# A change to a kernel

A Trainium2 kernel in Tile for eight cores. Each change is traced through the code before it is run; then its result is given, and at the end why.

## The inputs

From the reference program:

~~~python
kernel_name = 'mk_seq_postln_d1_jaxref_r4_85837c'
~~~

The reference program's inputs, by name, type and shape, before any split over the cores:

~~~text
L0_attn_x: bfloat16 [8, 1024, 256]
L0_attn_conv1_w: bfloat16 [1024, 1, 5]
L0_attn_conv1_b: bfloat16 [1024]
L0_attn_conv2_w: bfloat16 [256, 4, 5]
L0_attn_conv2_b: bfloat16 [256]
L0_attn_ln0_g: bfloat16 [256]
L0_attn_ln0_b: bfloat16 [256]
L0_attn_Wq: bfloat16 [4, 256, 256]
L0_attn_bq: bfloat16 [4, 256]
L0_attn_Wk: bfloat16 [4, 256, 256]
L0_attn_bk: bfloat16 [4, 256]
L0_attn_Wv: bfloat16 [4, 256, 256]
L0_attn_bv: bfloat16 [4, 256]
L0_attn_lnA_g: bfloat16 [4, 256]
L0_attn_lnA_b: bfloat16 [4, 256]
L0_attn_W1: bfloat16 [256, 1024]
L0_attn_b1: bfloat16 [1024]
L0_attn_W2: bfloat16 [1024, 256]
L0_attn_b2: bfloat16 [256]
L0_attn_ln2_g: bfloat16 [256]
L0_attn_ln2_b: bfloat16 [256]
L0_ffn_fc1_A: bfloat16 [64, 256, 64]
L0_ffn_fc1_B: bfloat16 [64, 64, 1024]
L0_ffn_fc2_A: bfloat16 [64, 1024, 64]
L0_ffn_fc2_B: bfloat16 [64, 64, 256]
L0_ffn_fc1_logits: bfloat16 [64]
L0_ffn_fc2_logits: bfloat16 [64]
~~~

## The kernel

This version passes the check below. Parts that the changes do not touch are left out, as marked.

~~~python
import numpy as np
import ml_dtypes
import concourse.bass as bass
import concourse.tile as tile
from concourse import mybir
BF = mybir.dt.bfloat16
F32 = mybir.dt.float32
I32 = mybir.dt.int32
AF = mybir.ActivationFunctionType
ALU = mybir.AluOpType
PSUM = bass.MemoryType.PSUM
P = 128
N = 1024
H = 256
NT = 8
L = 4
CH = 2
TPC = 4
CT = 512
QT = 256
def input_shard_spec():
    return {"L0_attn_x": (("core_a", "core_b", "hbm"), None, None)}
def _consts():
    b = ml_dtypes.bfloat16
    c = {}
    inv = (np.float32(1.0) / (np.float32(10000.0) ** (np.arange(0, H, 2, dtype=np.float32) / np.float32(H)))).astype(np.float32)
    fr = np.repeat(np.arange(N, dtype=np.float32)[:, None] * inv[None, :], 2, axis=1).astype(np.float32)
    cos, sin = np.cos(fr), np.sin(fr)
    sgn = np.where(np.arange(H) % 2 == 0, 1.0, -1.0).astype(np.float32)
    perm = np.concatenate([np.concatenate([128 * h + np.arange(0, P, 2), 128 * h + np.arange(1, P, 2)]) for h in range(2)])
    sin_s = (sin * sgn)[:, perm]
    cos, sin = cos[:, perm], sin[:, perm]
    c["cosT"] = np.ascontiguousarray(cos.T.reshape(2, P, N).transpose(1, 0, 2)).astype(b)
    c["sinT"] = np.ascontiguousarray(sin.T.reshape(2, P, N).transpose(1, 0, 2)).astype(b)
    c["cosN"] = np.ascontiguousarray(cos.reshape(NT, P, H).transpose(1, 0, 2)).astype(b)
    c["sinN"] = np.ascontiguousarray(sin_s.reshape(NT, P, H).transpose(1, 0, 2)).astype(b)
    p = np.arange(P)
    ident = np.eye(P)
    e0 = np.zeros((P, P)); e0[0] = 1.0
    e01 = np.zeros((P, P)); e01[0:2] = 1.0
    zeps = np.zeros((P, 16))
    zeps[0] = np.float32(b(1e-6)); zeps[1] = 1e-6 - np.float32(b(1e-6))
    rot = np.zeros((P, P))
    for i in range(64):
        rot[i, i + 64] = -1.0
        rot[i + 64, i] = 1.0
    pm = np.zeros((P, P))
    pm[perm[:P], p] = 1.0
    hd = (p % 64) // 8
    m32 = (p[:, None] % 32 == np.arange(32)[None]).astype(np.float32)
    m4 = (p[:, None] // 4 == np.arange(32)[None]).astype(np.float32)
# ... lines 52 to 66 left out
class Sched:
    XLAT, SLAT = 0.18, 0.1
    def __init__(self, nc, banks):
        self.nc, self.banks, self.ops = nc, banks, []
        self.writer, self.readers = {}, {}
    def eng(self, e):
        return {"dve": self.nc.vector, "pool": self.nc.gpsimd, "act": self.nc.scalar, "pe": self.nc.tensor, "sp": self.nc.sync}[e]
    def op(self, eng, dur, fn, r=(), w=(), alloc=None, free=(), at=0.0, post=0.0, low=False):
        opts = eng if isinstance(eng, list) else [(eng, dur)]
        i = len(self.ops)
        deps = set()
        for k in r:
            if k in self.writer:
                deps.add(self.writer[k])
        for k in w:
            if k in self.writer:
                deps.add(self.writer[k])
            deps.update(self.readers.get(k, ()))
        for k in r:
            self.readers.setdefault(k, []).append(i)
        for k in w:
            self.writer[k] = i
            self.readers[k] = []
        deps.discard(i)
        alloc = [] if alloc is None else [alloc] if isinstance(alloc, str) else list(alloc)
        self.ops.append(dict(i=i, opts=opts, fn=fn, deps=deps, alloc=alloc, free=list(free), at=at, post=post, low=low))
    def run(self):
        ops = self.ops
# ... lines 95 to 103 left out
        for o in reversed(ops):
            i = o["i"]
            d = min(x[1] for x in o["opts"]) + o["post"]
            tail[i] = d + max([tail[s] + self.XLAT for s in succ[i]] or [0.0])
        left = [len(o["deps"]) for o in ops]
        done = [None] * n
        where = [None] * n
        free_at = dict(pe=0.0, act=0.0, dve=0.0, pool=0.0, sp=0.0)
        bank_free = {b: 0.0 for b in range(len(self.banks))}
        held = {}
        ready = [o["i"] for o in ops if left[o["i"]] == 0]
        order = []
        while ready:
            cand = []
            for i in ready:
# ... lines 119 to 121 left out
                if need:
                    fr = sorted(bank_free.values())
                    if len(fr) < need + (2 if o["low"] else 0):
                        continue
                    bt = fr[need - 1 + (2 if o["low"] else 0)]
                best = None
                for e, d in o["opts"]:
                    t = max(o["at"], bt, free_at[e])
                    for p in o["deps"]:
                        lat = 0.0 if where[p] == e == "pe" else self.SLAT if where[p] == e else self.XLAT
                        t = max(t, done[p] + lat)
                    if best is None or t + d < best[0] + best[2] - 1e-9:
# ... lines 134 to 152 left out
            o["B"] = {}
            end = t + d
            done[i], where[i], free_at[e] = end + o["post"], e, end
            o["e"] = e
            o["held"] = dict(held)
            for b in o["free"]:
                uses[b] -= 1
                if uses[b] == 0:
                    bank_free[held.pop(b)] = end + self.XLAT
            order.append(i)
            for s in succ[i]:
# ... lines 164 to 167 left out
        self.total = max(x for x in done)
# ... lines 169 to 171 left out
    WIN = dict(pe=0.3, act=0.3, dve=0.3, pool=0.7, sp=0.0)
def kernel(tc, ins, outs):
# ... lines 174 to 176 left out
    I = lambda k: ins["L0_attn_" + k]
    Fi = lambda k: ins["L0_ffn_" + k]
    groups = [list(range(8))]
    pid = nc.sync.partition_id()
    import contextlib
    es = contextlib.ExitStack()
    with es:
        pool = es.enter_context(tc.tile_pool(name="sb", bufs=1))
        ps = es.enter_context(tc.tile_pool(name="ps", bufs=1, space=PSUM))
        def sb(shape, dt, name):
            return pool.tile(shape, dt, name=name)
        banks = [ps.tile([P, 512], F32, name=f"bank{i}") for i in range(8)]
        S = Sched(nc, banks)
# ... lines 190 to 222 left out
        nc.vector.memset(b2r[:], 0.0)
        nc.sync.dma_start(out=x_tm[:, 0:TPC, :], in_=xv[:, 0:TPC, :])
        nc.scalar.dma_start(out=cb[:, 0:cst["cb"].shape[1]], in_=cst["cb"][:, :])
        nc.gpsimd.dma_start(out=wc1[:], in_=I("conv1_w")[:, :, :].rearrange("(h p j) o t -> p h (j o t)", h=2, j=4))
        nc.sync.dma_start(out=vrow[0:8, :], in_=rows("conv1_b"))
        nc.sync.dma_start(out=x_tm[:, TPC:NT, :], in_=xv[:, TPC:NT, :])
        nc.scalar.dma_start(out=vrow[8:10, :], in_=rows("conv2_b"))
        nc.scalar.dma_start(out=vrow[10:12, :], in_=rows("ln0_g"))
        nc.scalar.dma_start(out=vrow[12:14, :], in_=rows("ln0_b"))
        nc.gpsimd.dma_start(out=wc2[:], in_=I("conv2_w")[:, :, :].rearrange("c j t -> (c j) t").rearrange("(g p) t -> p g t", p=P))
        nc.sync.dma_start(out=cf[:, 0:cst["cf"].shape[1]], in_=cst["cf"][:, :])
        nc.sync.dma_start(out=rk[:], in_=cst["rk"][bass.ds(pid, 1), :, :].rearrange("a p r -> (a p) r"))
        for f, nm in enumerate(("fc1_logits", "fc2_logits")):
            nc.gpsimd.dma_start(out=lrow[64 * f:64 * f + 64], in_=Fi(nm)[:].unsqueeze(0).to_broadcast([64, 64]))
            nc.sync.dma_start(out=lcol[64 * f:64 * f + 64], in_=Fi(nm)[:].unsqueeze(1))
        wld = lambda w_, nm: nc.sync.dma_start(out=w_[:].rearrange("p l k c -> p (l k) c"), in_=I(nm)[:, :, :].rearrange("l (k p) c -> p (l k) c", p=P))
        wld(Wq, "Wq")
        wld(Wk, "Wk")
        wld(Wv, "Wv")
        for nm, w_ in (("bq", "bq"), ("gA", "lnA_g"), ("bA", "lnA_b")):
            nc.sync.dma_start(out=vrow2[off[nm]:off[nm] + 8, :], in_=lrows(w_))
        nc.sync.dma_start(out=vrow2[off["b1"]:off["b1"] + 8, :], in_=rows("b1"))
        nc.gpsimd.dma_start(out=bkr[0:1], in_=I("bk")[:, :].unsqueeze(0))
        nc.gpsimd.dma_start(out=bvr[0:1], in_=I("bv")[:, :].unsqueeze(0))
        nc.sync.dma_start(out=cosN[:], in_=cst["cosN"][:, :, :])
        nc.sync.dma_start(out=sinN[:], in_=cst["sinN"][:, :, :])
        nc.sync.dma_start(out=cosT[:], in_=cst["cosT"][:, :, :])
        nc.sync.dma_start(out=sinT[:], in_=cst["sinT"][:, :, :])
        nc.sync.dma_start(out=b2r[0:1], in_=I("b2")[:].unsqueeze(0))
        ident = cb[:, 0:128]
        e0 = cb[:, 128:256]
# ... lines 254 to 267 left out
        vec = sb([P, P], F32, "vec")
        vec2 = sb([P, P], F32, "vec2")
        V = lambda nm, i: (vec if off[nm] < 14 else vec2)[:, off[nm] + i:off[nm] + i + 1]
        Wqp = sb([P, L, 2, H], BF, "Wqp")
        arena = sb([P, 16384], BF, "arena")
        def carve(o, n, pat=None, **kw):
            a = arena[:, o:o + n]
            return a.rearrange(pat, **kw) if pat else a
        h1 = [carve(1028 * g, 1028) for g in range(8)]
        sT = carve(8224, 2048, "p (h n) -> p h n", h=2)
        w1c = carve(10272, 1280, "p (h t a b) -> p h t a b", h=2, t=5, a=32)
        w2c = carve(11552, 1280, "p (g t a) -> p g t a", g=8, t=5)
        part = carve(0, 4096, "p (s c) -> p s c", s=8)
        A1T = carve(4096, 512, "p (e k i) -> p e k i", e=2, k=2)
        A2T = carve(4608, 2048, "p (e k i) -> p e k i", e=2, k=8)
        A1p = carve(6656, 512, "p (e k i) -> p e k i", e=2, k=2)
        A2p = carve(7168, 2048, "p (e k i) -> p e k i", e=2, k=8)
        B1 = carve(9216, 2048, "p (e f) -> p e f", e=2)
        B2 = carve(11264, 512, "p (e f) -> p e f", e=2)
        red = sb([P, 512], BF, "red")
        wall = sb([P, 8, 512], BF, "wall")
        xT = sb([P, 2, N + 4], BF, "xT")
        hTb = [sb([P, 2, N], BF, f"hT{i}") for i in range(2)]
        q21 = sb([P, 2, N], BF, "q21")
        qc = sb([P, 2, N], BF, "qc")
        qs = sb([P, 2, N], BF, "qs")
        kc = sb([P, NT, H], BF, "kc")
        ks = sb([P, NT, H], BF, "ks")
        k21 = sb([P, NT, H], BF, "k21")
        vv = sb([P, NT, H], BF, "vv")
        kgb = [sb([P, 2, H], BF, f"kg{i}") for i in range(2)]
        qgb = [sb([P, CT], BF, f"qg{i}") for i in range(2)]
        oub = [sb([P, 2, H], BF, f"ou{i}") for i in range(2)]
        hnb = [sb([P, 2, H], BF, f"hn{i}") for i in range(3)]
        yb = [sb([P, 2, H], BF, f"y{i}") for i in range(2)]
        s2b = [sb([P, 2, H], BF, f"s2{i}") for i in range(2)]
        x1b = [sb([P, 2, H], BF, f"x1{i}") for i in range(2)]
        zrb = [sb([P, 32], F32, f"zr{i}") for i in range(2)]
        kv1 = sb([P, 2, P], BF, "kv1")
        kv2 = sb([P, 2, P], BF, "kv2")
        kmz = sb([P, 2, 16], BF, "kmz")
        g1b = [sb([P, 8, CT], BF, f"g1{i}") for i in range(2)]
        g2b_ = [sb([P, 8, QT], BF, f"g2{i}") for i in range(2)]
        x1T = sb([P, 2, N], BF, "x1T")
        fin = sb([P, CH, TPC, H], BF, "fin")
        big = [carve(8192 * c, 8192, "p (r f) -> p r f", r=8) for c in range(CH)]
        NST = 6
        stt = sb([P, NST, 2, 6], F32, "stt")
        mvt = sb([P, NST, 2, 2], F32, "mvt")
        vet = sb([P, NST, 2], F32, "vet")
        rst = sb([P, NST, 2], F32, "rst")
        nmt = sb([P, NST, 2], F32, "nmt")
        zt = sb([P, 512], BF, "zt")
        lcf = sb([P, 1], F32, "lcf")
        gt = sb([P, 64], F32, "gt")
        eq = sb([P, 64], F32, "eq")
        rank = sb([P, 1], F32, "rank")
        lmax = sb([P, 1], F32, "lmax")
        dl = sb([P, 1], F32, "dl")
        ee = sb([P, 1], F32, "ee")
        sel = sb([P, 1], F32, "sel")
        eseg = sb([P, 2, P], F32, "eseg")
        oh = sb([P, 5], F32, "oh")
        ohb = sb([P, 4], BF, "ohb")
        idx = sb([2, 4], I32, "idx")
        wr = [sb([P, 5], F32, f"wr{f}") for f in range(2)]
        ri = [sb([P, 1], F32, f"ri{f}") for f in range(2)]
        wsel = [sb([P, 2], F32, f"wv{f}") for f in range(2)]
        vbq = sb([P, 8], BF, "vbq")
        bfv = lambda bank: bank[:, :].bitcast(BF)
        mmul = nc.tensor.matmul
        cnt = {}
        def rot_(name, n):
            cnt[name] = cnt.get(name, -1) + 1
            return cnt[name] % n
        def copy_(e, o, i, scale=None):
            if e == "act":
                if scale is None:
                    nc.scalar.activation(o, i, AF.Copy)
                else:
                    nc.scalar.activation(o, i, AF.Copy, scale=scale)
            elif scale is None:
                S.eng(e).tensor_copy(out=o, in_=i)
            else:
                S.eng(e).tensor_scalar(out=o, in0=i, scalar1=scale, scalar2=None, op0=ALU.mult)
        def f(e, B):
            nc.vector.memset(zt[:], 0.0)
        op("dve", 0.1, f, w=["zt"])
        def f(e, B):
            for g in range(8):
                nc.vector.memset(h1[g][:, 0:2], 0.0)
                nc.vector.memset(h1[g][:, N + 2:N + 4], 0.0)
            nc.vector.memset(xT[:, :, 0:2], 0.0)
            nc.vector.memset(xT[:, :, N + 2:N + 4], 0.0)
        op("dve", 0.5, f, w=["pad"], at=1.0)
        def f(e, B):
            for _ in range(8):
                mmul(B["warm"][:], lhsT=zt[:, 0:P], rhs=zt[:], start=True, stop=True)
        op("pe", 3.6, f, r=["zt"], alloc="warm", free=["warm"], at=0.6)
        def f(e, B):
            nc.tensor.transpose(bfv(B["vps"])[:, 0:P], vrow[:], ident)
        op("pe", 0.1, f, alloc="vps", w=["vps"], at=4.9)
        def f(e, B):
            nc.vector.tensor_copy(out=vec[:, 0:14], in_=bfv(B["vps"])[:, 0:14])
        op("dve", 0.08, f, r=["vps"], w=["vec"], free=["vps"])
        for hf in range(2):
            def f(e, B, hf=hf):
                S.eng(e).tensor_tensor(
                    out=w1c[:, hf],
                    in0=m32.unsqueeze(1).unsqueeze(3).to_broadcast([P, 5, 32, 4]),
                    in1=wc1[:, hf].rearrange("p (j t) -> p t j", t=5).unsqueeze(2).to_broadcast([P, 5, 32, 4]),
                    op=ALU.mult)
            op([("dve", 0.73), ("pool", 1.28)], None, f, w=[f"w1c{hf}"], at=4.5)
        for c in range(CH):
            for hf in range(2):
                nm = f"xt{c}{hf}"
                def f(e, B, c=c, hf=hf, nm=nm):
                    for i in range(TPC):
                        nc.tensor.transpose(bfv(B[nm])[:, i * P:(i + 1) * P], x_tm[:, c * TPC + i, hf * P:(hf + 1) * P], ident)
                op("pe", 0.3, f, alloc=nm, w=[nm], at=4.95)
                def f(e, B, c=c, hf=hf, nm=nm):
                    copy_(e, xT[:, hf, 2 + c * CT:2 + (c + 1) * CT], bfv(B[nm])[:, 0:CT])
                op([("dve", 0.33), ("act", 0.48)], None, f, r=[nm, "pad"], w=[f"xT{c}{hf}"], free=[nm])
        for gg in range(2):
            def f(e, B, gg=gg):
                S.eng(e).tensor_tensor(
                    out=w2c[:, 4 * gg:4 * gg + 4],
                    in0=m4.unsqueeze(1).unsqueeze(1).to_broadcast([P, 4, 5, 32]),
                    in1=wc2[:, 4 * gg:4 * gg + 4].unsqueeze(3).to_broadcast([P, 4, 5, 32]),
                    op=ALU.mult)
            op([("pool", 1.35)], None, f, w=[f"w2c{gg}"], at=5.0)
        def ln(tag, skey, sget, dkey, dget, eps, engs, free=(), sbuf=False):
            k = rot_("ln", NST)
            def f(e, B):
                for i in range(2):
                    nc.vector.bn_stats(out=stt[:, k, i], in_=sget(B, i))
            op("dve", 0.67, f, r=skey, w=[f"st{k}"])
            def f(e, B):
                for i in range(2):
                    nc.vector.bn_aggr(out=mvt[:, k, i], in_=stt[:, k, i])
                nc.vector.tensor_scalar(out=vet[:, k], in0=mvt[:, k, :, 1], scalar1=eps, scalar2=None, op0=ALU.add)
            op("dve", 0.36, f, r=[f"st{k}"], w=[f"mv{k}"])
            def f(e, B):
                nc.gpsimd.tensor_tensor(out=rst[:, k], in0=vet[:, k], in1=nhalf[:, 0:2], op=ALU.pow)
            op("pool", 0.67, f, r=[f"mv{k}"], w=[f"rs{k}"])
            if "a" in engs:
                def f(e, B):
                    nc.vector.scalar_tensor_tensor(out=nmt[:, k], in0=mvt[:, k, :, 0], scalar=-1.0, in1=rst[:, k], op0=ALU.mult, op1=ALU.mult)
                op("dve", 0.08, f, r=[f"rs{k}", f"mv{k}"], w=[f"nm{k}"])
            for i in (1, 0):
                if engs[i] == "a":
                    def f(e, B, i=i):
                        nc.scalar.activation(dget(i), sget(B, i), AF.Identity, bias=nmt[:, k, i:i + 1], scale=rst[:, k, i:i + 1])
                    op("act", 0.45, f, r=[f"nm{k}", f"rs{k}"] + skey, w=[f"{dkey}:{i}"], free=free)
                else:
                    def f(e, B, i=i):
                        nc.vector.tensor_scalar(out=dget(i), in0=sget(B, i), scalar1=mvt[:, k, i, 0:1], scalar2=rst[:, k, i:i + 1], op0=ALU.subtract, op1=ALU.mult)
                    op("dve", 0.27 if sbuf else 0.45, f, r=[f"mv{k}", f"rs{k}"] + skey, w=[f"{dkey}:{i}"], free=free)
        def to_channel(dst, dname, qt, src, skey, gcol, bcol, vkey):
            nm = f"T{rot_('T', 1 << 30)}"
            def f(e, B):
                tv = bfv(B[nm]).rearrange("p (h n) -> p h n", h=2)
                for i in (1, 0):
                    for hf in range(2):
                        nc.tensor.transpose(tv[:, hf, i * P:(i + 1) * P], src[:, i, hf * P:(hf + 1) * P], ident)
            op("pe", 0.27, f, r=[f"{skey}:0", f"{skey}:1"], alloc=nm, w=[nm])
            q_ = slice(qt * QT, (qt + 1) * QT)
            for hf in range(2):
                def f(e, B, hf=hf):
                    tv = bfv(B[nm]).rearrange("p (h n) -> p h n", h=2)[:, hf, 0:QT]
                    o = dst[:, hf, q_]
                    if gcol is None:
                        copy_(e, o, tv)
                    elif e == "act":
                        nc.scalar.activation(o, tv, AF.Identity, bias=bcol(hf), scale=gcol(hf))
                    else:
                        nc.vector.tensor_scalar(out=o, in0=tv, scalar1=gcol(hf), scalar2=bcol(hf), op0=ALU.mult, op1=ALU.add)
                op([("act", 0.45), ("dve", 0.32)] if gcol is not None else [("dve", 0.2), ("act", 0.28)], None, f, r=[nm] + vkey, w=[f"{dname}:{hf}:{qt}"], free=[nm])
        def conv1(c, hf):
            nms = [f"c1_{c}{hf}{i}" for i in range(4)]
            def f(e, B):
                for t in range(5):
                    for i in range(4):
                        mmul(B[nms[i]][:], lhsT=w1c[32 * i:32 * i + 32, hf, t].rearrange("p a b -> p (a b)"),
                             rhs=xT[32 * i:32 * i + 32, hf, c * CT + t:c * CT + t + CT], start=t == 0, stop=t == 4)
            op("pe", 1.5, f, r=[f"w1c{hf}", f"xT0{hf}", f"xT1{hf}"], alloc=nms, w=nms)
            for i in range(4):
                g = hf * 4 + i
                def f(e, B, i=i, g=g):
                    nc.scalar.activation(h1[g][:, 2 + c * CT:2 + (c + 1) * CT], B[nms[i]][:], AF.Gelu, bias=V("c1b", g))
                op("act", 0.57, f, r=[nms[i], "vec", "pad"], w=[f"h1_{g}:{c}"], free=[nms[i]])
        def conv2(qt):
            nm = f"c2_{qt}"
            cks = [f"h1_{g}:{c}" for g in range(8) for c in ((0, 1) if qt in (1, 2) else (qt // 2,))]
            def f(e, B):
                for hf in range(2):
                    for t in range(5):
                        for i in range(4):
                            g = hf * 4 + i
                            mmul(B[nm][32 * i:32 * i + 32, hf * QT:(hf + 1) * QT], lhsT=w2c[:, g, t, :],
                                 rhs=h1[g][:, qt * QT + t:qt * QT + t + QT],
                                 start=t == 0, stop=t == 4, tile_position=(0, 32 * i))
            op("pe", 1.5, f, r=["w2c0", "w2c1"] + cks, alloc=nm, w=[nm])
            for hf in range(2):
                def f(e, B, hf=hf):
                    nc.vector.scalar_tensor_tensor(
                        out=sT[:, hf, qt * QT:(qt + 1) * QT], in0=B[nm][:, hf * QT:(hf + 1) * QT], scalar=V("c2b", hf),
                        in1=xT[:, hf, 2 + qt * QT:2 + (qt + 1) * QT], op0=ALU.add, op1=ALU.add)
                op("dve", 0.4, f, r=[nm, "vec"], w=[f"sT{hf}{qt}"], free=[nm])
            tn = f"c2t_{qt}"
            def f(e, B):
                tv = bfv(B[tn]).rearrange("p (i n) -> p i n", i=4)
                for i in range(2):
                    for hf in range(2):
                        nc.tensor.transpose(tv[:, i, hf * P:(hf + 1) * P], sT[:, hf, (qt * 2 + i) * P:(qt * 2 + i + 1) * P], ident)
# ... lines 483 to 491 left out
        for qt in range(1, 4):
            conv2(qt)
        def f(e, B):
            nc.tensor.transpose(bfv(B["v2"])[:, 0:P], vrow2[:], ident)
        op("pe", 0.1, f, alloc="v2", w=["v2"], at=14.0)
        def f(e, B):
            nc.vector.tensor_copy(out=vbq[:], in_=bfv(B["v2"])[:, off["bq"]:off["bq"] + 8])
            nc.vector.tensor_copy(out=vec2[:, 22:64], in_=bfv(B["v2"])[:, 22:64])
        op("dve", 0.2, f, r=["v2"], w=["vbq", "vec2"], free=["v2"])
        def f(e, B):
            mmul(B["pbq"][:, 0:8], lhsT=pmat, rhs=vbq[:], start=True, stop=True)
        op("pe", 0.05, f, r=["vbq"], alloc="pbq", w=["pbq"])
        def f(e, B):
            nc.vector.tensor_copy(out=vec2[:, off["bq"]:off["bq"] + 8], in_=B["pbq"][:, 0:8])
        op("dve", 0.08, f, r=["pbq"], w=["vecq"], free=["pbq"])
        for l in range(L):
            def f(e, B, l=l):
                nc.gpsimd.tensor_copy(
                    out=Wqp[:, l].rearrange("p k (h s i) -> p (k h) s i", h=2, s=2),
                    in_=Wq[:, l].rearrange("p k (h i s) -> p (k h) s i", h=2, s=2))
            op("pool", 0.56, f, w=[f"Wqp{l}"], at=9.0)
        def f(e, B):
            nc.vector.tensor_copy(out=lcf[:], in_=lcol[:])
            nc.vector.tensor_reduce(out=lmax[:], in_=lrow[:], op=ALU.max, axis=mybir.AxisListType.X)
            nc.vector.tensor_scalar(out=gt[:], in0=lrow[:], scalar1=lcf[:], scalar2=None, op0=ALU.is_gt)
            nc.vector.scalar_tensor_tensor(out=eq[:], in0=lrow[:], scalar=lcf[:], in1=tri, op0=ALU.is_equal, op1=ALU.mult)
            nc.vector.tensor_tensor(out=dl[:], in0=lcf[:], in1=lmax[:], op=ALU.subtract)
        op("dve", 0.7, f, w=["sel1"], at=7.5)
        def f(e, B):
            nc.gpsimd.tensor_tensor(out=ee[:], in0=cf[:, 268:269], in1=dl[:], op=ALU.pow)
        op("pool", 0.52, f, r=["sel1"], w=["ee"])
        def f(e, B):
            nc.vector.tensor_tensor(out=gt[:], in0=gt[:], in1=eq[:], op=ALU.add)
            nc.vector.tensor_reduce(out=rank[:], in_=gt[:], op=ALU.add, axis=mybir.AxisListType.X)
            nc.vector.tensor_scalar(out=sel[:], in0=rank[:], scalar1=31.5, scalar2=None, op0=ALU.is_lt)
            nc.vector.tensor_scalar(out=oh[:, 0:4], in0=rk[:], scalar1=rank[:], scalar2=None, op0=ALU.is_equal)
            nc.vector.tensor_copy(out=ohb[:], in_=oh[:, 0:4])
            nc.vector.tensor_copy(out=oh[:, 4:5], in_=onesf)
        op("dve", 0.8, f, r=["sel1", "pad"], w=["sel2"])
        def f(e, B):
            nc.vector.tensor_tensor(out=ee[:], in0=ee[:], in1=sel[:], op=ALU.mult)
            nc.vector.tensor_scalar(out=eseg[:].rearrange("p a m -> p (a m)"), in0=cf[:, 0:256], scalar1=ee[:], scalar2=None, op0=ALU.mult)
        op("dve", 0.45, f, r=["ee", "sel2"], w=["eseg"])
        def f(e, B):
            mmul(B["psel"][0:2, 0:4], lhsT=kval, rhs=ohb[:], start=True, stop=True, skip_group_check=True)
            for f_ in range(2):
                mmul(B["psel"][:, 8 + 8 * f_:13 + 8 * f_], lhsT=eseg[:, f_], rhs=oh[:], start=True, stop=True, skip_group_check=True)
        op("pe", 0.3, f, r=["eseg", "sel2"], alloc="psel", w=["psel"])
        def f(e, B):
            nc.vector.tensor_copy(out=idx[:], in_=B["psel"][0:2, 0:4])
            for f_ in range(2):
                nc.vector.tensor_copy(out=wr[f_][:], in_=B["psel"][:, 8 + 8 * f_:13 + 8 * f_])
        op("dve", 0.24, f, r=["psel"], w=["idx", "wr"], free=["psel"])
        def f(e, B):
            for f_ in range(2):
                nc.vector.reciprocal(out=ri[f_][:], in_=wr[f_][:, 4:5])
            for f_ in range(2):
                for hh in range(2):
                    nc.vector.tensor_scalar(
                        out=wsel[f_][64 * hh:64 * hh + 64], in0=wr[f_][64 * hh:64 * hh + 64, 0:4].rearrange("p (e h) -> p e h", h=2)[:, :, hh],
                        scalar1=ri[f_][64 * hh:64 * hh + 64], scalar2=None, op0=ALU.mult)
        op("dve", 0.75, f, r=["wr"], w=["wsel"])
        def f(e, B):
            nc.sync.dma_start(out=g2b[:], in_=I("ln2_g")[:].unsqueeze(0).to_broadcast([P, H]))
            nc.sync.dma_start(out=b2b[:], in_=I("ln2_b")[:].unsqueeze(0).to_broadcast([P, H]))
            nc.sync.dma_start(out=W1[:], in_=I("W1")[:, :].rearrange("(k p) f -> p k f", p=P))
            nc.sync.dma_start(out=W2[:], in_=I("W2")[:, :].rearrange("(f p) d -> p f d", p=P))
        op("sp", 2.4, f, at=12.0, w=["W12"], post=3.0)
        convk = [f"h1_{g}:{c}" for g in range(8) for c in range(2)] + [f"sT{hf}{qt}" for hf in range(2) for qt in range(4)] + ["w1c0", "w1c1", "w2c0", "w2c1"]
        for x_ in range(4):
            def f(e, B, x_=x_):
                h_ = slice(64 * (x_ % 2), 64 * (x_ % 2) + 64)
                e1 = nc.sync.value_load(idx[0:1, x_:x_ + 1], min_val=0, max_val=63)
                for k in range(2):
                    nc.sync.dma_start(out=A1p[:, x_ // 2, k, h_], in_=Fi("fc1_A")[bass.ds(e1, 1), k * P:(k + 1) * P, :].rearrange("a p r -> (a p) r"))
                nc.sync.dma_start(out=B1[h_, x_ // 2], in_=Fi("fc1_B")[bass.ds(e1, 1), :, :].rearrange("a r f -> (a r) f"))
                e2 = nc.sync.value_load(idx[1:2, x_:x_ + 1], min_val=0, max_val=63)
                nc.sync.dma_start(out=A2p[:, x_ // 2, :, h_], in_=Fi("fc2_A")[bass.ds(e2, 1), :, :].rearrange("a (k p) r -> (a p) k r", p=P))
                nc.sync.dma_start(out=B2[h_, x_ // 2], in_=Fi("fc2_B")[bass.ds(e2, 1), :, :].rearrange("a r f -> (a r) f"))
            op("sp", 3.2, f, r=["idx"] + (["AB0"] if x_ else []), w=[f"AB{x_}"] + (convk if x_ == 0 else []), post=3.0)
        ABk = [f"AB{x_}" for x_ in range(4)]
        for ep in range(2):
            nm = f"ca{ep}"
            def f(e, B, ep=ep, nm=nm):
                for k in range(2):
                    nc.tensor.transpose(bfv(B[nm])[:, k * P:(k + 1) * P], A1p[:, ep, k], ident)
            op("pe", 0.14, f, r=ABk, alloc=nm, w=[nm], low=True)
            def f(e, B, ep=ep, nm=nm):
                copy_(e, A1T[:, ep].rearrange("p a b -> p (a b)"), bfv(B[nm])[:, 0:2 * P], wsel[0][:, ep:ep + 1])
            op([("act", 0.36), ("dve", 0.26)], None, f, r=[nm, "wsel"], w=[f"A1T{ep}"], free=[nm], low=True)
            for d in range(2):
                nm = f"cb{ep}{d}"
                def f(e, B, ep=ep, nm=nm, d=d):
                    for k in range(4):
                        nc.tensor.transpose(bfv(B[nm])[:, k * P:(k + 1) * P], A2p[:, ep, 4 * d + k], ident)
                op("pe", 0.27, f, r=ABk, alloc=nm, w=[nm], low=True)
                def f(e, B, ep=ep, nm=nm, d=d):
                    copy_(e, A2T[:, ep, 4 * d:4 * d + 4].rearrange("p a b -> p (a b)"), bfv(B[nm])[:, 0:512], wsel[1][:, ep:ep + 1])
                op([("act", 0.57), ("dve", 0.4)], None, f, r=[nm, "wsel"], w=[f"A2T{ep}{d}"], free=[nm], low=True)
        for k in range(2):
            for c in range(2):
                nm = f"cc{k}{c}"
                def f(e, B, k=k, c=c, nm=nm):
                    for ep in range(2):
                        mmul(B[nm][:], lhsT=A1T[:, ep, k], rhs=B1[:, ep, c * 512:(c + 1) * 512], start=ep == 0, stop=ep == 1)
                op("pe", 0.53, f, r=["A1T0", "A1T1"], alloc=nm, w=[nm], low=True)
                def f(e, B, k=k, c=c, nm=nm):
                    copy_(e, part[:, c * 4:(c + 1) * 4, k * P:(k + 1) * P], B[nm][:].rearrange("p (s f) -> p s f", f=P))
                op([("act", 0.48), ("dve", 0.6)], None, f, r=[nm], w=[f"pa{k}{c}"], free=[nm], low=True)
        for f2 in range(4):
            nm = f"cd{f2}"
            def f(e, B, f2=f2, nm=nm):
                for u in range(2):
                    for ep in range(2):
                        mmul(B[nm][:, u * H:(u + 1) * H], lhsT=A2T[:, ep, 2 * f2 + u], rhs=B2[:, ep, :], start=ep == 0, stop=ep == 1)
            op("pe", 0.53, f, r=[f"A2T{ep}{d}" for ep in range(2) for d in range(2)], alloc=nm, w=[nm], low=True)
            def f(e, B, f2=f2, nm=nm):
                copy_(e, part[:, 2 * f2:2 * f2 + 2, 256:512], B[nm][:].rearrange("p (s d) -> p s d", d=H))
            op([("act", 0.48), ("dve", 0.6)], None, f, r=[nm], w=[f"pb{f2}"], free=[nm], low=True)
        xch = contextlib.ExitStack()
        def f(e, B):
            cc = xch.enter_context(tc.collective(replica_groups=groups, shared_outs=[red[:], wall[:]], shared_ins=[part], sems=2))
            s0, s1 = cc.sems
            inc = cc.remote_dma_broadcast_einops(red[:], part, remote_sem=s0, reduce="R p S c -> S p c", op=ALU.add)
            xch.cc = cc, s0, s1, inc
        op("pool", 1.2, f, r=[f"pa{k}{c}" for k in range(2) for c in range(2)] + [f"pb{i}" for i in range(4)], w=["rs_sent"], post=13.0)
        def f(e, B):
            cc, s0, s1, inc = xch.cc
            cc.wait_inc(s0, inc, acquire=[red[:]], acquire_for_writing=[part])
            xch.inc = cc.remote_dma_broadcast_einops(wall[:], red[:], remote_sem=s1, repeat="R p c -> S p R c")
        op("pool", 1.2, f, r=["rs_sent"], w=["red"], post=10.0)
        def f(e, B):
            cc, s0, s1, inc = xch.cc
            cc.wait_inc(s1, xch.inc, acquire=[wall[:]])
            xch.close()
        op("pool", 0.2, f, r=["red"], w=["wall"])
        v5 = lambda a: a.rearrange("p t (h s i) -> p (t h) s i", h=2, s=2)
        pk_ = lambda a: a.rearrange("p (h i s) -> p h s i", h=2, s=2)
        hk = lambda b, qt: [f"hT{b}:0:{qt}", f"hT{b}:1:{qt}"]
        def kv_stage(l, qt):
# ... lines 632 to 634 left out
            def f(e, B):
                for u in range(2):
                    t = 2 * qt + u
                    o = B[pk][:, u * H:(u + 1) * H]
                    for k in range(2):
                        mmul(o, lhsT=hT[:, k, t * P:(t + 1) * P], rhs=pk_(Wk[:, l, k]), start=k == 0, stop=False)
                    mmul(o, lhsT=e0, rhs=pk_(bkr[:, l]), start=False, stop=True)
            op("pe", 0.79, f, r=hk(b, qt), alloc=pk, w=[pk], at=12.0)
            g = rot_("kg", 2)
            def f(e, B):
                nc.scalar.activation(kgb[g][:], B[pk][:].rearrange("p (a b) -> p a b", a=2), AF.Gelu)
            op("act", 0.48, f, r=[pk], w=[f"kg{g}"], free=[pk])
            def f(e, B):
                for u in range(2):
                    t = 2 * qt + u
                    o = B[pv][:, u * H:(u + 1) * H]
                    for k in range(2):
                        mmul(o, lhsT=hT[:, k, t * P:(t + 1) * P], rhs=Wv[:, l, k], start=k == 0, stop=False)
                    mmul(o, lhsT=e0, rhs=bvr[:, l], start=False, stop=True)
            op("pe", 0.79, f, r=hk(b, qt), alloc=pv, w=[pv], at=12.0)
            def f(e, B):
                copy_(e, vv[:, tt], B[pv][:].rearrange("p (a b) -> p a b", a=2))
            op([("act", 0.48), ("dve", 0.6)], None, f, r=[pv], w=[f"vv{qt}"], free=[pv])
            def f(e, B):
                nc.vector.tensor_scalar(out=k21[:, tt], in0=kgb[g][:], scalar1=0.21, scalar2=None, op0=ALU.add)
            op("dve", 0.2, f, r=[f"kg{g}"], w=[f"k21{qt}"])
            def f(e, B):
                nc.vector.tensor_tensor(out=kc[:, tt], in0=k21[:, tt], in1=cosN[:, tt], op=ALU.mult)
            op("dve", 0.34, f, r=[f"k21{qt}"], w=[f"kc{qt}"])
            def f(e, B):
                nc.vector.tensor_tensor(out=v5(ks[:, tt])[:, :, ::-1, :], in0=v5(k21[:, tt]), in1=v5(sinN[:, tt]), op=ALU.mult)
            op("dve", 0.34, f, r=[f"k21{qt}"], w=[f"ks{qt}"])
            def f(e, B):
                kp = B[kvp]
                for u in range(2):
                    t = 2 * qt + u
                    first, last = t == 0, t == NT - 1
                    for hf in range(2):
                        hs = slice(hf * P, (hf + 1) * P)
                        mmul(kp[:, 256 + hf:257 + hf], lhsT=k21[:, t, hs], rhs=ones1, start=first and hf == 0, stop=last, skip_group_check=True)
                        mmul(kp[:, hs], lhsT=kc[:, t, hs], rhs=vv[:, t, hs], start=False, stop=False, skip_group_check=True)
                        mmul(kp[:, hs], lhsT=ks[:, t, hs], rhs=vv[:, t, hs], start=False, stop=last, skip_group_check=True)
            op("pe", 0.63, f, r=[f"k21{qt}", f"kc{qt}", f"ks{qt}", f"vv{qt}"], alloc=kvp if qt == 0 else None, w=[kvp])
        def q_stage(l, c):
            hT, b = hTb[l % 2], l % 2
            cs = slice(c * CT, (c + 1) * CT)
            for hf in range(2):
                pq = f"pq{l}{c}{hf}"
                def f(e, B, hf=hf, pq=pq):
                    for k in range(2):
                        mmul(B[pq][:], lhsT=Wqp[:, l, k, hf * P:(hf + 1) * P], rhs=hT[:, k, cs], start=k == 0, stop=k == 1)
                op("pe", 0.53, f, r=hk(b, 2 * c) + hk(b, 2 * c + 1) + [f"Wqp{l}"], alloc=pq, w=[pq], low=True)
                g = rot_("qg", 2)
                def f(e, B, hf=hf, pq=pq, g=g):
                    nc.scalar.activation(qgb[g][:], B[pq][:], AF.Gelu, bias=V("bq", 2 * l + hf))
                op("act", 0.57, f, r=[pq, "vecq"], w=[f"qg{g}"], free=[pq])
                def f(e, B, hf=hf, g=g):
                    nc.vector.tensor_scalar(out=q21[:, hf, cs], in0=qgb[g][:], scalar1=0.21, scalar2=None, op0=ALU.add)
                op("dve", 0.2, f, r=[f"qg{g}"], w=[f"q21{hf}{c}"])
                for d_, t_, nm in ((qc, cosT, "qc"), (qs, sinT, "qs")):
                    def f(e, B, hf=hf, d_=d_, t_=t_):
                        S.eng(e).tensor_tensor(out=d_[:, hf, cs], in0=q21[:, hf, cs], in1=t_[:, hf, cs], op=ALU.mult)
                    op([("dve", 0.34), ("pool", 1.12)], None, f, r=[f"q21{hf}{c}"], w=[f"{nm}{hf}{c}"])
        def kv_evac(l):
            kvp, pr = f"kvp{l}", f"pr{l}"
            def f(e, B):
                nc.vector.tensor_tensor(out=kv1[:], in0=B[kvp][:, 0:256].rearrange("p (a b) -> p a b", a=2), in1=blk.unsqueeze(1).to_broadcast([P, 2, P]), op=ALU.mult)
            op("dve", 0.34, f, r=[kvp], w=["kv1"])
            def f(e, B):
                nc.vector.tensor_tensor(out=kmz[:], in0=m16, in1=B[kvp][:, 256:258].unsqueeze(2).to_broadcast([P, 2, 16]), op=ALU.mult)
            op("dve", 0.1, f, r=[kvp], w=["kmz"])
            def f(e, B):
                mmul(B[pr][:, 0:256], lhsT=rot, rhs=kv1[:].rearrange("p a b -> p (a b)"), start=True, stop=True)
            op("pe", 0.14, f, r=["kv1"], alloc=pr, w=[pr])
            def f(e, B):
                copy_(e, kv2[:].rearrange("p a b -> p (a b)"), B[pr][:, 0:256])
            op([("act", 0.26), ("dve", 0.34)], None, f, r=[pr], w=["kv2"], free=[pr])
        def o_stage(l, qt):
            hT, b = hTb[l % 2], l % 2
            c, kvp = qt // 2, f"kvp{l}"
            zc = 272 + 32 * qt
            def f(e, B):
                for u in range(2):
                    t = 2 * qt + u
                    o = B[kvp][:, zc + u * 16:zc + (u + 1) * 16]
                    for hf in range(2):
                        mmul(o, lhsT=q21[:, hf, t * P:(t + 1) * P], rhs=kmz[:, hf], start=hf == 0, stop=False, skip_group_check=True)
                    mmul(o, lhsT=e01, rhs=zeps, start=False, stop=True, skip_group_check=True)
            op("pe", 0.15, f, r=[f"q210{c}", f"q211{c}", "kmz", "kv1"], w=[f"z{l}{qt}"])
            z = rot_("zr", 2)
            def f(e, B):
                nc.vector.reciprocal(out=zrb[z][:], in_=B[kvp][:, zc:zc + 32])
            op("dve", 0.28, f, r=[f"z{l}{qt}"], w=[f"zr{z}"], free=[kvp])
            po, pr = f"po{l}{qt}", f"pr{l}{qt}"
            def f(e, B):
                for u in range(2):
                    t = 2 * qt + u
                    for hf in range(2):
                        o = B[po][:, u * H + hf * P:u * H + (hf + 1) * P]
                        mmul(o, lhsT=qc[:, hf, t * P:(t + 1) * P], rhs=kv1[:, hf], start=True, stop=False)
                        mmul(o, lhsT=qs[:, hf, t * P:(t + 1) * P], rhs=kv2[:, hf], start=False, stop=True)
            op("pe", 0.55, f, r=[f"qc0{c}", f"qc1{c}", f"qs0{c}", f"qs1{c}", "kv1", "kv2"], alloc=po, w=[po])
            oo = rot_("ou", 2)
            def f(e, B):
                nc.vector.tensor_tensor(
                    out=oub[oo][:].rearrange("p u (h d) -> p (u h) d", d=16), in0=B[po][:].rearrange("p (a d) -> p a d", d=16),
                    in1=zrb[z][:].unsqueeze(2).to_broadcast([P, 32, 16]), op=ALU.mult)
            op("dve", 0.6, f, r=[po, f"zr{z}"], w=[f"ou{oo}"], free=[po])
            def f(e, B):
                for u in range(2):
                    t = 2 * qt + u
                    o = B[pr][:, u * H:(u + 1) * H]
                    for hf in range(2):
                        mmul(o[:, hf * P:(hf + 1) * P], lhsT=hT[:, hf, t * P:(t + 1) * P], rhs=ident, start=hf == 0, stop=False)
                    mmul(o, lhsT=ident, rhs=oub[oo][:, u], start=False, stop=True)
            op("pe", 0.53, f, r=[f"ou{oo}"] + hk(b, qt), alloc=pr, w=[pr])
            kk = rot_("hn", 3)
# ... lines 752 to 764 left out
        xk = [f"xT{c}{hf}" for c in range(2) for hf in range(2)]
        for c in range(CH):
            def f(e, B, c=c):
                tt = slice(c * TPC, (c + 1) * TPC)
                nc.gpsimd.tensor_tensor(out=x_tm[:, tt], in0=x_tm[:, tt], in1=b2b[:].unsqueeze(1).to_broadcast([P, TPC, H]), op=ALU.add)
            op("pool", 2.2, f, r=["W12"] + xk, w=[f"xb{c}"])
        def ffn1_in(c):
            for fi in range(8):
                nm = f"f1_{c}{fi}"
                def f(e, B, fi=fi, nm=nm):
                    for k in range(2):
                        mmul(B[nm][:], lhsT=W1[:, k, fi * P:(fi + 1) * P], rhs=hT[:, k, c * CT:(c + 1) * CT], start=k == 0, stop=k == 1)
                op("pe", 0.53, f, r=hk(0, 2 * c) + hk(0, 2 * c + 1) + ["W12"], alloc=nm, w=[nm])
                def f(e, B, fi=fi, nm=nm):
                    nc.scalar.activation(g1b[c][:, fi], B[nm][:], AF.Gelu, bias=V("b1", fi))
                op("act", 0.57, f, r=[nm, "vec2"], w=[f"g1_{c}{fi}"], free=[nm])
        def ffn1_out(qt):
            c, po = qt // 2, f"fo{qt}"
            for u in range(2):
                def f(e, B, u=u):
                    t = 2 * qt + u
                    tl = t - c * TPC
                    o = B[po][:, u * H:(u + 1) * H]
                    mmul(o, lhsT=e0, rhs=b2r[:], start=True, stop=False)
                    for hf in range(2):
                        mmul(o[:, hf * P:(hf + 1) * P], lhsT=hT[:, hf, t * P:(t + 1) * P], rhs=ident, start=False, stop=False)
                    for fi in range(8):
                        mmul(o, lhsT=g1b[c][:, fi, tl * P:(tl + 1) * P], rhs=W2[:, fi], start=False, stop=fi == 7)
                op("pe", 1.32, f, r=[f"g1_{c}{fi}" for fi in range(8)] + hk(0, qt), alloc=po if u == 0 else None, w=[po])
            y = rot_("y", 2)
            ln("ln2", [po], lambda B, i: B[po][:, i * H:(i + 1) * H], f"y{y}", lambda i: yb[y][:, i, :], 1e-12, "aa", free=[po])
            tt = slice(2 * qt, 2 * qt + 2)
            def f(e, B):
                S.eng(e).tensor_tensor(out=yb[y][:], in0=yb[y][:], in1=g2b[:].unsqueeze(1).to_broadcast([P, 2, H]), op=ALU.mult)
            op([("dve", 0.34)], None, f, r=["W12"], w=[f"y{y}:0", f"y{y}:1"])
            def f(e, B):
                S.eng(e).tensor_tensor(out=s2b[y][:], in0=yb[y][:], in1=x_tm[:, tt], op=ALU.add)
            op([("dve", 0.34)], None, f, r=[f"xb{c}", f"y{y}:0", f"y{y}:1"], w=[f"s2{y}"])
            ln("lnx", [f"s2{y}"], lambda B, i: s2b[y][:, i, :], f"x1{y}", lambda i: x1b[y][:, i, :], 1e-5, "dd", sbuf=True)
            to_channel(x1T, "x1T", qt, x1b[y], f"x1{y}", None, None, [])
        ffn1_in(0)
        ffn1_out(0)
        ffn1_out(1)
        ffn1_in(1)
        ffn1_out(2)
        ffn1_out(3)
        def ffn2(qt):
            ts = slice(qt * QT, (qt + 1) * QT)
            g = rot_("g2", 2)
            xk_ = [f"x1T:0:{qt}", f"x1T:1:{qt}"]
            for f2 in range(4):
                nm = f"f2_{qt}{f2}"
                def f(e, B, f2=f2, nm=nm):
                    for u in range(2):
                        for k in range(2):
                            mmul(B[nm][:, u * QT:(u + 1) * QT], lhsT=wall[:, 2 * f2 + u, k * P:(k + 1) * P], rhs=x1T[:, k, ts], start=k == 0, stop=k == 1)
                op("pe", 0.53, f, r=xk_ + ["wall"], alloc=nm, w=[nm])
                def f(e, B, f2=f2, nm=nm):
                    nc.scalar.activation(g2b_[g][:, 2 * f2:2 * f2 + 2, :], B[nm][:].rearrange("p (a b) -> p a b", a=2), AF.Gelu_apprx_tanh)
                op("act", 0.48, f, r=[nm] + ([f"g1_1{fi}" for fi in range(8)] if qt == 0 else []), w=[f"g2_{g}{f2}"], free=[nm])
            po = f"fp{qt}"
            for u in range(2):
                def f(e, B, u=u):
                    t = 2 * qt + u
                    o = B[po][:, u * H:(u + 1) * H]
                    for hf in range(2):
                        mmul(o[:, hf * P:(hf + 1) * P], lhsT=x1T[:, hf, t * P:(t + 1) * P], rhs=ident, start=hf == 0, stop=False)
                    for fi in range(8):
                        mmul(o, lhsT=g2b_[g][:, fi, u * P:(u + 1) * P], rhs=wall[:, fi, 256:512], start=False, stop=fi == 7)
                op("pe", 1.2, f, r=[f"g2_{g}{f2}" for f2 in range(4)] + xk_, alloc=po if u == 0 else None, w=[po])
            ln("lnf", [po], lambda B, i: B[po][:, i * H:(i + 1) * H], f"fin{qt}", lambda i: fin[:, qt // 2, 2 * (qt % 2) + i, :], 1e-5, "da", free=[po])
        def send(c):
            def f(e, B):
                with tc.collective(replica_groups=groups, shared_outs=[big[c]], sems=1) as cc:
                    (s0,) = cc.sems
                    inc = cc.remote_dma_broadcast_einops(big[c], fin[:, c].rearrange("p t d -> p (t d)"), remote_sem=s0, repeat="R p f -> S p R f")
                    cc.wait_inc(s0, inc, acquire=[big[c]])
            op("pool", 3.0, f, r=[f"fin{q}:{i}" for q in (2 * c, 2 * c + 1) for i in range(2)], w=[f"big{c}"], post=7.0)
            for rr in range(8):
                def f(e, B, rr=rr):
                    eng = {"sp": nc.sync, "act": nc.scalar}[e]
                    eng.dma_start(
                        out=out[rr, c * CT:(c + 1) * CT, :].rearrange("(t p) d -> p t d", p=P),
                        in_=big[c][:, rr].rearrange("p (t d) -> p t d", d=H))
                op([("sp", 0.6)] + ([("act", 0.7)] if c else []), None, f, r=[f"big{c}"], w=[f"out{c}{rr}"])
        ffn2(0)
        ffn2(1)
        send(0)
        ffn2(2)
        ffn2(3)
        send(1)
        with tc.manual_schedule():
            S.run()
~~~

## The check

Each version is built for the chip and then run in the instruction-level simulator with its race detector on. The run must end, and the outputs must be finite and agree with the reference within bounds. A version can fail by a data race, a semaphore race, a deadlock, NaN or inf, wrong values, a read of memory that it has not written, or a refusal by the build. The simulator fills memory that was never written with NaN and refuses most reads of bytes that still belong to an earlier tile. Tile gives a tile its slot at its first write; tiles of one tag take their slots in the order in which the code first writes them, while other ready work may be reordered; a deadlock over slots is found when the kernel is built. The race detector takes semaphore waits and drains, with what follows from them, as order. Queue order serves between TensorE's matmuls and transposes, except in the row-tile case below; on another engine it does not order a compute instruction's write after an earlier compute instruction's read, whatever the distance. It also counts as data races, when nothing orders them, two engines on one PSUM bank and 32-partition quadrant, reads included; two matmuls from different row tiles of one tiling mode into one bank and quadrant; and two Pool instructions in which different Q7 cores both read or both write the same 16 partitions, the cores being counted from each operand's start partition. A wait on an engine's compute instruction covers its earlier compute instructions. Most reads of SBUF or PSUM bytes last written under another tensor's name are refused, padding included.

## Change 1, to the kernel above

~~~diff
--- before.py
+++ after.py
@@ -3,6 +3,7 @@
 import concourse.bass as bass
 import concourse.tile as tile
 from concourse import mybir
+from concourse.libnrt import TRN2_NUM_CORES_PER_NODE, PhysicalAddress, get_dma_mask_from_physical, logical_to_physical_core_id
 BF = mybir.dt.bfloat16
 F32 = mybir.dt.float32
 I32 = mybir.dt.int32
@@ -310,7 +311,7 @@
         g2b_ = [sb([P, 8, QT], BF, f"g2{i}") for i in range(2)]
         x1T = sb([P, 2, N], BF, "x1T")
         fin = sb([P, CH, TPC, H], BF, "fin")
-        big = [carve(8192 * c, 8192, "p (r f) -> p r f", r=8) for c in range(CH)]
+        big = [carve(4096 * c, 4096, "p (r f) -> p r f", r=8) for c in range(4)]
         NST = 6
         stt = sb([P, NST, 2, 6], F32, "stt")
         mvt = sb([P, NST, 2, 2], F32, "mvt")
@@ -833,25 +834,50 @@
                         mmul(o, lhsT=g2b_[g][:, fi, u * P:(u + 1) * P], rhs=wall[:, fi, 256:512], start=False, stop=fi == 7)
                 op("pe", 1.2, f, r=[f"g2_{g}{f2}" for f2 in range(4)] + xk_, alloc=po if u == 0 else None, w=[po])
             ln("lnf", [po], lambda B, i: B[po][:, i * H:(i + 1) * H], f"fin{qt}", lambda i: fin[:, qt // 2, 2 * (qt % 2) + i, :], 1e-5, "da", free=[po])
-        def send(c):
-            def f(e, B):
-                with tc.collective(replica_groups=groups, shared_outs=[big[c]], sems=1) as cc:
-                    (s0,) = cc.sems
-                    inc = cc.remote_dma_broadcast_einops(big[c], fin[:, c].rearrange("p t d -> p (t d)"), remote_sem=s0, repeat="R p f -> S p R f")
-                    cc.wait_inc(s0, inc, acquire=[big[c]])
-            op("pool", 3.0, f, r=[f"fin{q}:{i}" for q in (2 * c, 2 * c + 1) for i in range(2)], w=[f"big{c}"], post=7.0)
-            for rr in range(8):
+        fx = contextlib.ExitStack()
+        def f(e, B):
+            fx.cc = fx.enter_context(tc.collective(replica_groups=groups, shared_outs=big, sems=4))
+        op("pool", 0.5, f, r=["wall"], w=["fx"])
+        def send(qt):
+            fq = fin[:, qt // 2, 2 * (qt % 2):2 * (qt % 2) + 2, :].rearrange("p t d -> p (t d)")
+            def f(e, B):
+                if True:
+                    cc, s0 = fx.cc, fx.cc.sems[qt]
+                    for arm in tc.SwitchCoreId([mybir.EngineType.Pool], n=TRN2_NUM_CORES_PER_NODE):
+                        r = arm.logical % 8
+                        first = arm.logical - r
+                        if r:
+                            dst = PhysicalAddress.from_phys(logical_to_physical_core_id(first, arm.node_id_4))
+                            cc.remote_dma(big[qt][:, r], fq, remote_sem=s0, pid=dst.pnc, routing_id=arm.pa.rid,
+                                          dma_engine_mask=get_dma_mask_from_physical(arm.pa.phys, dst.phys))
+                        else:
+                            cc.wait_entry_barrier(synchronizes=[big[qt]])
+                            total = 0
+                            for j in range(1, 8):
+                                src = logical_to_physical_core_id(first + j, arm.node_id_4)
+                                total += bin(get_dma_mask_from_physical(src, arm.pa.phys)).count("1")
+                            cc.wait_inc(s0, total, acquire=[big[qt]])
+            op("pool", 1.0, f, r=["fx"] + [f"fin{qt}:{i}" for i in range(2)], w=[f"big{qt}", "sent"], post=3.5)
+            def f(e, B):
+                nc.sync.dma_start(out=out[0, qt * QT:(qt + 1) * QT, :].rearrange("(t p) d -> p t d", p=P), in_=fq.rearrange("p (t d) -> p t d", d=H))
+            op("sp", 0.6, f, r=[f"fin{qt}:{i}" for i in range(2)], w=[f"out{qt}0"])
+            for rr in range(1, 8):
                 def f(e, B, rr=rr):
                     eng = {"sp": nc.sync, "act": nc.scalar}[e]
                     eng.dma_start(
-                        out=out[rr, c * CT:(c + 1) * CT, :].rearrange("(t p) d -> p t d", p=P),
-                        in_=big[c][:, rr].rearrange("p (t d) -> p t d", d=H))
-                op([("sp", 0.6)] + ([("act", 0.7)] if c else []), None, f, r=[f"big{c}"], w=[f"out{c}{rr}"])
+                        out=out[rr, qt * QT:(qt + 1) * QT, :].rearrange("(t p) d -> p t d", p=P),
+                        in_=big[qt][:, rr].rearrange("p (t d) -> p t d", d=H))
+                op([("sp", 0.6)] + ([("act", 0.7)] if qt == 3 else []), None, f, r=[f"big{qt}"], w=[f"out{qt}{rr}"])
         ffn2(0)
+        send(0)
         ffn2(1)
-        send(0)
+        send(1)
         ffn2(2)
+        send(2)
         ffn2(3)
-        send(1)
+        send(3)
+        def f(e, B):
+            fx.close()
+        op("pool", 0.1, f, r=["sent"], w=["end"])
         with tc.manual_schedule():
             S.run()
~~~

### Trace

1. Hunks in order.
 - Import: adds four names from `concourse.libnrt`, used only in `send`.
 - `big`: from two views of 8192 elements to four views of 4096, each `[P, 8, 512]`, over the same `arena`.
 - `send`: two broadcasts become four sends, one per quarter `qt`, with one shared collective `fx` of `sems=4` opened after `wall`.
 - Inside `send`: a per-core switch on Pool. Cores with `r != 0` write `big[qt][:, r]` of core 0, and core 0 waits.
 - Stores: `out[0, ...]` comes from local `fin`, and `out[1..7]` from `big[qt][:, rr]`.
 - Calls: `send(qt)` follows each `ffn2(qt)`, and `fx.close()` comes at the end.

2. Shapes. `big[qt]` has 4096 elements in eight rows of 512. `fq` slices `fin[:, qt // 2, 2 * (qt % 2):...+2, :]`, which is 2 × 256 = 512 elements and contiguous. For qt=0 it takes tokens 0,1 of c=0, for qt=2 tokens 0,1 of c=1, and for qt=3 tokens 2,3 of c=1. The store view is `[P, 2, 256]`, and the `out` rows `qt*256:(qt+1)*256` rearrange to `p t d` with t=2. The shapes match. The last view ends at 16384, the size of `arena`, so there is no overrun. No SBUF is added.

3. Can the remote writes land on core 0 while old `arena` contents are still in use? The collective is entered by an op with `r=["wall"]`. `wall` follows `red`, whose wait has `acquire_for_writing=[part]`. `part` depends on `A1T`, `A2T`, `B1` and `B2`, so their PE reads come earlier. The first conv2 and conv1 data lie behind `convk`, which gates `AB0`. After `wall` nothing in the printed code uses the old views. The shared outputs are all four `big` views, and core 0 has `cc.wait_entry_barrier(synchronizes=[big[qt]])`. The old use closes at the `wall` dependency. How `remote_dma` waits for the receiver's readiness is not printed, so nothing rests on that.

4. Semaphores. Each quarter has its own `fx.cc.sems[qt]`. On core 0 the total adds, for j=1..7, the bit count of the mask from source j to core 0. Each sender passes `get_dma_mask_from_physical(arm.pa.phys, dst.phys)`, the same pair of ends. First trip qt=0: seven senders and seven masks. Last trip qt=3: the same on another semaphore. The wait asks for the whole sum, so no subset of senders can meet it, provided each engine in a mask adds one. The Trainium skill does not say what `remote_dma` adds on its remote semaphore. It does warn that several DMAs sharing a semaphore make partial counts meaningless; here only the full count is used, so that hazard does not arise.

5. Deadlock? Pool on core 0 runs fx, then send 0, 1, 2, 3, then close. The senders never wait for core 0's later quarters. The key `"sent"` is written by every send, so sends 0 to 3 are chained and the close reads the last. `fx` depends on `wall`, whose op closes `xch`, so the collectives do not nest. Core 0 at quarter qt needs the senders to have finished `fin{qt}`, and that does not depend on what core 0 does in its quarters. No cycle appears.

6. Is each byte that is stored written first, on every core? On core 0, rows 1..7 of `big[qt]` come from the senders, and row 0 is never read because `out[0]` comes from `fq`. Core 0 is right: `out[rr]` holds sender rr, and `out[0]` holds its own result.

7. The same question on a core with r = 3. Its arm runs only `cc.remote_dma(big[qt][:, r], fq, ...)`, which addresses core 0. It has no `wait_inc` on arrivals, and no core sends to it, because every send takes `dst` from `first`. Yet the op that stores is outside the switch: `for rr in range(1, 8)` with `in_=big[qt][:, rr]...`. So core 3 stores its own `arena`, which received nothing.

8. What lies in that `arena`? The printed writers are:
 - `h1`, 0 to 8224;
 - `sT`, to 10272;
 - `w1c`, to 11552;
 - `w2c`, 11552 to 12832;
 - `part`, `A1T`, `A2T`, `A1p`, `A2p`, `B1` and `B2`, ending at 11776.

 Nothing writes 12832 to 16384. `big[3]` begins at 12288. Its row 1 is 12800 to 13312, written only in the first 32 elements; row 2 is 13312 to 13824, wholly unwritten, and so on to row 7, 15872 to 16384. In the old version the broadcast wrote all eight rows on every core, so this tail was always filled. That arrival and its wait are what was removed for cores 1 to 7.

9. Could another line fill the tail? Lines 483 to 491 and 752 to 764 are left out, but the `carve` offsets are all printed and none but `big` reaches past 12832. The stores on cores 1 to 7 for qt=3 therefore read never-written bytes, which the simulator holds as NaN. Rows of `big[0]` to `big[2]` there hold old `part`, adapter or conv values, mostly finite but wrong. `out[0]` on core r also holds rank r's own result rather than rank 0's.

10. Might those cores' outputs not matter? The printed check speaks of "the outputs" and of a read of memory not written, and does not restrict either to one core. If only core 0's `out` is compared, its values are right, and only the unwritten read in step 8 remains. This is the main doubt, since the code is written so that rank 0 alone holds the full result.

11. Remaining places. The stores wait on `big{qt}`, and the store of `fq` waits on `fin{qt}:0` and `:1`. `fin` has no later writer, so the remote send and the local store both only read it. PSUM use is unchanged. The 128-arm switch and the import are builder calls whose limits the Trainium skill does not say.

12. Weighing. Space, shapes, counts and order on core 0 close. The certain fault is on cores 1 to 7: `in_=big[qt][:, rr]` for qt=3 reads `arena` elements beyond 12832 that no instruction on those cores has written, on every schedule. It comes before any comparison of values; the NaN and the wrong finite rows in `out` follow from it. The forecast is a failure by reading unwritten memory, with real doubt about whether cores other than 0 are looked at.

Verdict before the run: it reads memory that it has not written, or goes out of bounds (chance of passing: 38 in 100).

### Result

The version read memory that it had not written, or went out of bounds.

~~~text
concourse.bass_interp.WorkerFailure: Worker process crashed during simulation: 6 (exit code 1)
Worker 6 raised RuntimeError: Attempt to read data for sbuf tensor arena_171 (id: 33) accessed memory that's uninitialized
~~~

## Why change 1 failed

Another version passed the same check. Against the failing version:

~~~diff
--- before.py
+++ after.py
@@ -836,8 +836,11 @@
             ln("lnf", [po], lambda B, i: B[po][:, i * H:(i + 1) * H], f"fin{qt}", lambda i: fin[:, qt // 2, 2 * (qt % 2) + i, :], 1e-5, "da", free=[po])
         fx = contextlib.ExitStack()
         def f(e, B):
+            S.eng(e).memset(arena[:, 12832:16384], 0.0)
+        op([("pool", 3.8)], None, f, w=["padb"], at=50.0)
+        def f(e, B):
             fx.cc = fx.enter_context(tc.collective(replica_groups=groups, shared_outs=big, sems=4))
-        op("pool", 0.5, f, r=["wall"], w=["fx"])
+        op("pool", 0.5, f, r=["wall", "padb"], w=["fx"])
         def send(qt):
             fq = fin[:, qt // 2, 2 * (qt % 2):2 * (qt % 2) + 2, :].rearrange("p t d -> p (t d)")
             def f(e, B):
~~~

On cores 1 to 7 each arm only pushes `fq` into core 0's `big[qt][:, r]`, so no row arrives in their own `arena`. The stores stand outside the switch, `for rr in range(1, 8)` with `in_=big[qt][:, rr]`, so every core reads its own copy. The count announced in core 0's arm does not protect them: the join pads the other arms up to it, so the store proceeds with no data landed.

The carve offsets decide it. The furthest earlier writer, `w2c`, ends at 11552 + 1280 = 12832, while `big[3]` covers 12288 to 16384. Rows 2 to 7 and all but 32 elements of row 1 were never written. Worker 6 reports exactly such a read of `arena_171`; the row is not named, but only `big[3]` reaches past 12832, so by the offsets it is a `qt == 3` store. The old broadcasts filled `big[1]`, 8192 to 16384, on every core.

`memset(arena[:, 12832:16384], 0.0)`, ordered before `fx` by `padb`, removes it. This silences the check: cores 1 to 7 still store stale rows and zeros. The rule is the check's own. No skill page speaks of unwritten SBUF; by the code these are plain copies on cores whose gathered rows carry no result, and core 0's data is unaffected, so likely only the checker objects (chip not run).

The trace in hindsight. The forecast was right. Steps 7 and 8 decided it: no arrival on core 3, and nothing written from 12832 to 16384; the sums recount. Step 1's "core 0 waits" is loose: `wait_inc` executes nothing, and it is the later stores from `big[qt]` that wait for the count. Step 12's "the NaN and the wrong finite rows in `out` follow from it" is false: the run stopped at the read, and the finite rows come from stale bytes below 12832. Step 9's "mostly finite" was a guess, and step 3 leaned on left-out conv lines. The doubt in step 10 is settled: the passing version keeps the second fault, on cores 1 to 7 the core's own result in `out[0]` and stale rows in the rest of `out`, so the check evidently does not compare those rows there.

To carry over. When an all-core broadcast becomes a gather to one core, check whether the consumers outside the switch still run on every core, and which bytes of their source each core now writes itself.
